# A change to a kernel

A Trainium2 kernel in raw Bass. Each change is traced through the code before it is run; then its result is given, and at the end why.

## The inputs

From the reference program:

~~~python
kernel_name = 'mk_metaformer_d2_conv_nchw256_64aa11'
~~~

The reference program's inputs, by name, type and shape:

~~~text
x: float32 [4, 256, 32, 32]
L0_conv_ln_g: float32 [256]
L0_conv_ln_b: float32 [256]
L0_conv_w_in: float32 [256, 1024]
L0_conv_w_conv: float32 [512, 1, 3, 3]
L0_conv_b_conv: float32 [512]
L0_conv_w_xproj: float32 [4, 48, 512]
L0_conv_w_dt: float32 [4, 512, 16]
L0_conv_b_dt: float32 [4, 512]
L0_conv_A_log: float32 [4, 512, 16]
L0_conv_Ds: float32 [4, 512]
L0_conv_onorm_g: float32 [512]
L0_conv_onorm_b: float32 [512]
L0_conv_w_out: float32 [512, 256]
L0_ffn_Wr: float32 [256, 8]
L0_ffn_br: float32 [8]
L0_ffn_W1: float32 [8, 256, 256]
L0_ffn_b1: float32 [8, 256]
L0_ffn_g1: float32 [8, 256]
L0_ffn_be1: float32 [8, 256]
L0_ffn_m1: float32 [8, 256]
L0_ffn_v1: float32 [8, 256]
L0_ffn_W2: float32 [8, 256, 256]
L0_ffn_b2: float32 [8, 256]
L0_ffn_g2: float32 [8, 256]
L0_ffn_be2: float32 [8, 256]
L0_ffn_m2: float32 [8, 256]
L0_ffn_v2: float32 [8, 256]
L0_ffn_Wo: float32 [8, 256, 256]
L0_ffn_bo: float32 [8, 256]
L1_ffn_router_w: float32 [8, 256]
L1_ffn_w1: float32 [8, 682, 256]
L1_ffn_w2: float32 [8, 256, 682]
L1_ffn_w3: float32 [8, 682, 256]
~~~

## The kernel

This version passes the check below. Parts that the changes do not touch are left out, as marked.

~~~python
import concourse.bass as bass
from concourse import mybir
from contextlib import ExitStack
F32 = mybir.dt.float32
BF16 = mybir.dt.bfloat16
ALU = mybir.AluOpType
ACT = mybir.ActivationFunctionType
AX_X = mybir.AxisListType.X
P = 128
B, C, H, W = 4, 256, 32, 32
L = H * W
DI = 2 * C
DB = DI // P
NST = 16
NE = 8
R = C // 16
def front_stage(nc, x_d, win_d, lng_d, wconv_d, bconv_d, ident_d, xu_d, xc_d, sz_d):
# ... lines 18 to 24 left out
    with ExitStack() as ctx:
        def sb(name, shape, dt=F32):
            return ctx.enter_context(nc.sbuf_tensor("fr_" + name, shape, dt))
        def ps(name, shape):
            return ctx.enter_context(nc.psum_tensor("fr_" + name, shape, F32))
        def sem(name):
            s = ctx.enter_context(nc.semaphore("fr_" + name))
            numbers.append(s.num)
            return s
# ... lines 34 to 46 left out
        ident = sb("ident", [P, P])
# ... lines 48 to 80 left out
        def _(sp):
            for dst, s in ((win, win_d), (lng, lng_d), (wcv, wconv_d), (bcv, bconv_d), (ident, ident_d)):
# ... lines 83 to 251 left out
                pool.tensor_tensor(xu[:], x[:], u[:], ALU.add).then_inc(s_xu, 1)
            body(0)
            with pool.Fori(1, B) as i:
                body(i)
        @block.vector
        def _(dve):
            dve.sem_inc(s_xi, FREE)
            def centre(i, r, t):
                dve.wait_ge(s_mean, 2 * i + r + 1)
                for c in range(CB):
                    op = dve.tensor_tensor(halves(xm[:, c, :]), halves(t[:, c, :]), stp[:], ALU.subtract)
                op.then_inc(s_xm, 1)
            def rdev(i, r):
                dve.wait_ge(s_sd, 2 * i + r + 1)
                dve.reciprocal(rs[:], sd[:]).then_inc(s_rs, 1)
                dve.wait_ge(s_rs, 2 * i + r + 1)
                for t in range(L // P):
                    op = dve.tensor_scalar(dg[:, t, :], ident[:], rs[:, t:t + 1], None, ALU.mult)
                op.then_inc(s_dg, 1)
            def scale(i, r, t):
                dve.wait_ge(s_rb, 2 * i + r + 1)
                for c in range(CB):
                    op = dve.tensor_tensor(halves(t[:, c, :]), halves(xm[:, c, :]), stp[:], ALU.mult)
                op.then_inc(s_nrm, 1)
            def taps(i, lo, hi):
                for t in range(lo, hi):
                    for k in range(DVB):
                        shifted = xpad[:, PEB + k, t // 3:t // 3 + H, t % 3:t % 3 + W]
                        sums = cacc[:, k, :].rearrange("p (a b) -> p a b", b=W)
                        tap = wcv[:, PEB + k, t:t + 1]
                        if t == 0:
                            if k == 0:
                                dve.wait_ge(s_xi, 2 * DB * i + FREE)
                                dve.wait_ge(s_xc, XC * (i - 1) + FREE)
                            op = dve.tensor_scalar(sums, shifted, tap, None, ALU.mult)
                        else:
                            dve.wait_ge(s_tap, 9 * DVB * (i - 1) + DVB * (t - 1) + k + 1)
                            op = dve.scalar_tensor_tensor(out=sums, in0=shifted, scalar=tap, in1=sums,
                                                          op0=ALU.mult, op1=ALU.add)
                        op.then_inc(s_tap, 1)
            def body(i, front, conv):
                if not front:
                    taps(i, 0, 9)
                    return
                centre(i, 0, x)
                if conv:
                    taps(i, 0, 3)
                rdev(i, 0)
                scale(i, 0, u)
                if conv:
                    taps(i, 3, 4)
                centre(i, 1, u)
                if conv:
                    taps(i, 4, 9)
                rdev(i, 1)
                scale(i, 1, xn)
                dve.wait_ge(s_nrm, 2 * i + 2)
                for c in range(CB):
                    dve.tensor_scalar(xn[:, c, :], xn[:, c, :], lng[:, c, 0:1], lng[:, c, 1:2],
                                      ALU.mult, ALU.add).then_inc(s_xn, 1)
                for v in range(2 * DB):
                    d, h = v // 2, v % 2
                    dve.wait_ge(s_pxi, 2 * DB * i + v + 1)
                    dve.tensor_copy(xpad[:, d, 1 + h * (H // 2):1 + (h + 1) * (H // 2), 1:1 + W],
                                    xip[:].rearrange("p (a b) -> p a b", b=W)).then_inc(s_xi, 1)
            dve.memset(xpad[:], 0.0).then_inc(s_pad, 1)
            dve.wait_ge(s_w, 16 * 5)
            for c in range(PEB):
                for t in range(9):
                    op = dve.tensor_scalar(dconv[:, c, t, :], ident[:], wcv[:, c, t:t + 1], None, ALU.mult)
            op.then_inc(s_dcv, 1)
            dve.wait_ge(s_pad, 1)
            rounds(dve, body)
    return range(min(numbers), max(numbers) + 1)
def scan_stage(nc, xc_d, wx_d, wdt_d, bdt_d, alog_d, ds_d, ident_d, rows_d, turn_d, ysum_d):
    KORDER = (0, 2, 1, 3)
    IMG = 16
    NG = B * IMG
    NK = NG // DB
    NU = NG * NST
# ... lines 332 to 343 stand in the diff
            return ctx.enter_context(nc.sbuf_tensor("sc_" + name, shape, dt))
        def ps(name, shape):
            return ctx.enter_context(nc.psum_tensor("sc_" + name, shape, F32))
        def sem(name):
            s = ctx.enter_context(nc.semaphore("sc_" + name))
            numbers.append(s.num)
            return s
        src = sb("src", [P, SRC, L])
        yacc = sb("yacc", [P, TB, DI])
        wx = sb("wx", [P, 2, DB, ROWS])
        wdt = sb("wdt", [ROWS, 2, DI])
        bdt = sb("bdt", [P, 4, DB])
        nega = sb("nega", [P, 4, DB, NST])
        ds4 = sb("ds4", [P, DB, 4])
        dsum = sb("dsum", [P, DB])
        skip = sb("skip", [P, DB, P])
# ... lines 360 to 366 stand in the diff
        brow = sb("brow", [P, NV, L])
        crow = sb("crow", [P, CRING, L])
        da = sb("da", [P, DAS, L])
        dbx = sb("dbx", [P, DBXS, L])
        hst = sb("hst", [P, HS, L])
        hc = sb("hc", [P, HCS, L])
        yps = ps("yps", [P, TB, P])
        ring = ps("ring", [P, TILES3, L])
        s_w, s_yst, s_cst, s_aexp = sem("weights_in"), sem("y_stored"), sem("consts"), sem("a_exp")
        s_out, s_back = sem("half_sum_out"), sem("half_sum_turned")
        s_src = [sem(f"src_in{i}") for i in range(SRC)]
        s_b = [sem(f"b_row_in{i}") for i in range(NV)]
        s_c = [sem(f"c_row_in{i}") for i in range(CRING)]
        s_xp, s_xd, s_row, s_btp, s_bt, s_tab = (sem("xproj"), sem("xdbl"), sem("rows_stored"), sem("b_turn_psum"),
# ... lines 381 to 386 stand in the diff
        def info(g):
            return g // IMG, KORDER[g % IMG // DB], g % DB
        def unit(U):
            return U // NST, U % NST
        def is_v(U):
            return U % NST in VN
        def vrank(U):
            return U // NST * NV + sum(n < U % NST for n in VN)
        def grank(U):
            return U // NST * NGN + sum(n < U % NST for n in GN)
        def wait_hc(eng, U):
            if is_v(U):
                eng.wait_ge(s_hv, vrank(U) + 1)
            else:
                eng.wait_ge(s_hg, grank(U) + 1)
        def drained(eng, g):
            b, gs = g // IMG, g % IMG
            if gs < DB:
                eng.wait_ge(s_dra, DB * b + gs + 1)
            else:
                eng.wait_ge(s_drd, (IMG - DB) * b + gs - DB + 1)
        def halves(ap):
            return ap.rearrange("p (h l) -> p h l", h=2)
        events = {}
        def hand_out(key, released_by, count):
            events[key] = (len(events), released_by, count)
        for h in range(2):
            hand_out(("xproj", 0, h), s_xd, h + 1)
        hand_out(("bt", 0), s_bt, 1)
        hand_out(("dt", 0), s_rl, 1)
        hand_out(("ut", 0), s_ut, 1)
        for U in range(-2, NU):
            if U + 2 < NU:
                if is_v(U + 2):
                    hand_out(("x", U + 2), s_hv, vrank(U + 2) + 1)
                else:
                    hand_out(("x", U + 2), s_h, U + 3)
            g, n = unit(U)
            if U >= 0 and g + 1 < NG:
                if n == DT_AT:
                    hand_out(("dt", g + 1), s_rl, g + 2)
                if n == TURN_AT:
                    hand_out(("ut", g + 1), s_ut, g + 2)
                if g % DB == 2 and g + 2 < NG:
                    kq = g // DB + 1
                    if kq % 2 == 0 and n in XP_AT:
                        h = XP_AT.index(n)
                        hand_out(("xproj", kq // 2, h), s_xd, kq + h + 1)
                    if n == BT_AT:
                        hand_out(("bt", kq), s_bt, kq + 1)
        order = list(events)
        def tile(*key):
            return ring[:, events[key][0] % TILES3, :]
        def wait_tile(eng, *key):
            at = events[key][0] - TILES3
            if at >= 0:
                _, released_by, count = events[order[at]]
                eng.wait_ge(released_by, count)
        block = ctx.enter_context(nc.Block())
        @block.sync
        def _(sp):
            for dst, s in ((wx, wx_d), (wdt, wdt_d), (bdt, bdt_d), (nega, alog_d), (ds4, ds_d), (ident, ident_d)):
                sp.dma_start(dst[:], s).then_inc(s_w, 16)
            def source_in(g):
                b, k, c = info(g)
                sp.dma_start(src[:, g % SRC, :], xc_d[b, k % 2, :, c, :]).then_inc(s_src[g % SRC], 16)
            def rows_out(pq):
                sp.wait_ge(s_xd, 2 * pq + 2)
                for m in range(2):
                    sp.dma_start(rows_d[pq % 2, m], xdbl[MEMBER * m:MEMBER * m + 2 * NST, :]).then_inc(s_row, 16)
            def row(kq, r):
                return rows_d[kq // 2 % 2, kq % 2, r:r + 1, :].to_broadcast([P, L])
            def b_row(kq, v):
                sp.dma_start(brow[:, v, :], row(kq, VN[v])).then_inc(s_b[v], 16)
            def columns(rows, w):
                return rows.rearrange("(h t w) d -> w h t d", h=H, w=4)[w]
            def store(b):
                for w in range(4):
                    sp.dma_start(columns(ysum_d[b], w), yacc[w * W:(w + 1) * W]).then_inc(s_yst, 16)
            for g in range(SRC):
                source_in(g)
            rows_out(0)
            sp.wait_ge(s_row, 32)
            for v in range(NV):
                b_row(0, v)
            for U in range(NU):
                g, n = unit(U)
                b, k, c = info(g)
                kq, gs = g // DB, g % IMG
                if n == 0 and g >= 1 and g + SRC - 1 < NG:
                    sp.wait_ge(s_dtx, g)
                    sp.wait_ge(s_ns, NST * (g - 1) + 1)
                    if g >= 3 and (g + SRC - 1) % DB == 0:
                        sp.wait_ge(s_xp, 2 * ((g - 1) // PAIR) + 2)
                    source_in(g + SRC - 1)
                if n == 6 and gs == 0 and b > 0:
                    drained(sp, g - 1)
                    store(b - 1)
                if n == 6 and gs == 2 * DB:
                    drained(sp, g - 1)
                    sp.dma_start(turn_d.rearrange("(t p) d -> p t d", p=P), yacc[:]).then_inc(s_out, 16)
                if n == 10 and gs == 2 * DB:
                    sp.wait_ge(s_out, 16 * (b + 1))
                    for w in range(4):
                        sp.dma_start(yacc[w * W:(w + 1) * W], columns(turn_d, w)).then_inc(s_back, 16)
                if U >= CRING:
                    wait_hc(sp, U - CRING)
                sp.dma_start(crow[:, U % CRING, :], row(kq, NST + n)).then_inc(s_c[U % CRING], 16)
                if g % PAIR == PAIR - 2 and n == NST - 1 and kq + 1 < NK:
                    rows_out((kq + 1) // 2)
                if g % PAIR == PAIR - 1 and n == 0 and kq + 1 < NK:
                    sp.wait_ge(s_row, 32 * ((kq + 1) // 2 + 1))
                done = U - CRING - 1
                if done >= 0 and done // NST % DB == 3 and is_v(done) and done // NST + 1 < NG:
                    sp.wait_ge(s_db, vrank(done) + 1)
                    b_row(done // NST // DB + 1, VN.index(done % NST))
            drained(sp, NG - 1)
            store(B - 1)
            sp.wait_ge(s_yst, 64 * B)
        @block.tensor
        def _(pe):
            def xproj(pq, h, blocks):
                if blocks[0] == 0:
                    wait_tile(pe, "xproj", pq, h)
                out = tile("xproj", pq, h)[0:ROWS, 0:L // 2]
                for c in blocks:
                    i = PAIR * pq + c
                    pe.wait_ge(s_src[i % SRC], 16 * (i // SRC + 1))
                    mm = pe.matmul(out, wx[:, pq % 2, c, :], halves(src[:, i % SRC, :])[:, h, :],
                                   start=(c == 0), stop=(c == DB - 1))
                if blocks[-1] == DB - 1:
                    mm.then_inc(s_xp, 1)
            def turn_b(kq):
                wait_tile(pe, "bt", kq)
                pe.wait_ge(s_xd, 2 * (kq // 2) + 2)
                out = tile("bt", kq)
                rows = slice(MEMBER * (kq % 2), MEMBER * (kq % 2) + NST)
                for t in range(TB):
                    mm = pe.transpose(out[:, t * NST:(t + 1) * NST], xdbl[rows, t * P:(t + 1) * P], ident[rows, rows])
                mm.then_inc(s_btp, 1)
            def dt_rows(g):
                pq, m, c = g // PAIR, g // DB % 2, g % DB
                rows = slice(MEMBER * m + 2 * NST, MEMBER * m + 2 * NST + R)
                wait_tile(pe, "dt", g)
                pe.wait_ge(s_xd, 2 * pq + 2)
                for h in range(2):
                    mm = pe.matmul(halves(tile("dt", g))[:, h, :], wdt[rows, pq % 2, c * P:(c + 1) * P],
                                   halves(xdbl[rows, :])[:, h, :], start=True, stop=True)
                mm.then_inc(s_dtp, 1)
            def turn_u(g):
                wait_tile(pe, "ut", g)
                pe.wait_ge(s_dtx, g + 1)
                out = tile("ut", g)
                for t in range(TB):
                    mm = pe.transpose(out[:, t * P:(t + 1) * P], dtx[:, g % 2, t * P:(t + 1) * P], ident[:])
# ... lines 542 to 555 stand in the diff
                for t in range(TB):
                    pe.matmul(yps[:, t, :], src[:, g % SRC, t * P:(t + 1) * P], skip[:, c, :],
                              start=(t % 4 == 0), stop=False, skip_group_check=True)
            def nsum(U):
                g, n = unit(U)
                _, k, _ = info(g)
                if n == 0:
                    if g > 0:
                        drained(pe, g - 1)
                    if k == 0:
                        skip_term(g)
                wait_hc(pe, U)
                for t in range(TB):
                    mm = pe.matmul(yps[:, t, :], hc[:, U % HCS, t * P:(t + 1) * P], ident[:],
                                   start=(n == 0 and k != 0 and t % 4 == 0), stop=(n == NST - 1),
                                   is_transpose=True, skip_group_check=True)
                mm.then_inc(s_ns, 1)
            pe.wait_ge(s_w, 16 * 6)
            xproj(0, 0, range(DB))
            xproj(0, 1, range(DB))
            turn_b(0)
            dt_rows(0)
            turn_u(0)
            pe.wait_ge(s_cst, 3)
            for U in range(-2, NU + 2):
                g, n = unit(U)
                if U >= 2 and not is_v(U - 2):
                    nsum(U - 2)
                if U + 2 < NU and not is_v(U + 2):
                    inputs(U + 2)
                if 1 <= U <= NU and is_v(U - 1):
                    nsum(U - 1)
                if U >= 0 and g + 1 < NG:
                    if n == DT_AT:
                        dt_rows(g + 1)
                    if n == TURN_AT:
                        turn_u(g + 1)
                    if g % PAIR == PAIR - 2 and g + 2 < NG:
                        for h in range(2):
                            if n in (XP_AT[h], XP_AT[h] + 1):
                                part = n - XP_AT[h]
                                xproj(g // PAIR + 1, h, range(part * DB // 2, (part + 1) * DB // 2))
                    if g % DB == 2 and g + 2 < NG:
                        if n == BT_AT:
                            turn_b(g // DB + 1)
        @block.scalar
        def _(act):
            act.preload_act_table_set("natural_log_exp_and_others")
            act.wait_ge(s_w, 16 * 6)
            act.activation(nega[:], nega[:], ACT.Exp).then_inc(s_aexp, 1)
            def xdbl_copy(pq, h):
                act.wait_ge(s_xp, 2 * pq + h + 1)
                if pq > 0:
                    act.wait_ge(s_dtp, PAIR * pq)
                    act.wait_ge(s_row, 32 * pq)
                    act.wait_ge(s_btp, 2 * pq)
                act.activation(halves(xdbl[:])[:, h, :], tile("xproj", pq, h)[0:ROWS, 0:L // 2],
                               ACT.Copy).then_inc(s_xd, 1)
# ... lines 614 to 625 stand in the diff
                        act.wait_ge(s_fl, grank((DB * kq - 1) * NST + n) + 1)
                op = act.activation(table[:, r, t, :], ident[:], ACT.Identity, scale=bt[:, kq % 2, t, n:n + 1])
                if t == TB - 1:
                    op.then_inc(s_tab, 1)
            def softplus(g):
                _, k, c = info(g)
                bias = bdt[:, k, c:c + 1]
                a, r, pre = dtx[:, g % 2, :], dt[:, g % 2, :], tile("dt", g)
                act.wait_ge(s_dtp, g + 1)
                if g >= 2:
                    act.wait_ge(s_db, NV * (g - 1))
                    act.wait_ge(s_utp, g - 1)
                    act.wait_ge(s_da, NST * (g - 1))
                act.activation(a, pre, ACT.Abs, bias=bias).then_inc(s_ab, 1)
                act.activation(r, pre, ACT.Relu, bias=bias).then_inc(s_rl, 1)
            def softplus_exp(g):
                a = dtx[:, g % 2, :]
                act.wait_ge(s_ab, g + 1)
                act.activation(a, a, ACT.Exp, scale=-1.0).then_inc(s_e, 1)
            def softplus_ln(g):
                a = dtx[:, g % 2, :]
                act.wait_ge(s_e, g + 1)
                act.activation(a, a, ACT.Ln, bias=1.0).then_inc(s_ln, 1)
            def ut_copy(g):
                act.wait_ge(s_utp, g + 1)
                if g >= 2:
                    act.wait_ge(s_fl, NGN * (g - 1))
                act.activation(ut[:, g % 2].rearrange("p t d -> p (t d)"), tile("ut", g), ACT.Copy).then_inc(s_ut, 1)
            def decay(U):
                g, n = unit(U)
                _, k, c = info(g)
                act.wait_ge(s_dt, g + 1)
                if is_v(U):
                    wait_tile(act, "x", U)
                    out = tile("x", U)
                else:
                    r = grank(U)
                    if r >= DAS:
                        q, m = divmod(r - DAS, NGN)
# ... lines 665 to 670 stand in the diff
                    act.wait_ge(s_yst, 64 * b)
                act.wait_ge(s_ns, NST * (g + 1))
                act.activation(yacc[:, :, c * P:(c + 1) * P], yps[:], ACT.Copy).then_inc(s_dra, 1)
            xdbl_copy(0, 0)
            xdbl_copy(0, 1)
            bt_copy(0)
            softplus(0)
            softplus_exp(0)
            softplus_ln(0)
            for o in range(4 * TB):
                table_op(0, o)
            act.wait_ge(s_cst, 2)
            ut_copy(0)
            for U in range(-2, NU):
                if U + 2 < NU:
                    decay(U + 2)
                if U < 0:
                    continue
                g, n = unit(U)
                b, k, c = info(g)
                if n == 1 and g > 0 and (g - 1) % IMG < DB:
                    drain(g - 1)
                if g + 1 < NG:
                    if n == DT_AT + 1:
                        softplus(g + 1)
                    if n == DT_AT + 2:
                        softplus_exp(g + 1)
                    if n == DT_AT + 3:
                        softplus_ln(g + 1)
                    if n == TURN_AT + 1:
                        ut_copy(g + 1)
                    if c == 2 and g + 2 < NG:
                        if g % PAIR == PAIR - 2 and n - 2 in XP_AT:
# ... lines 704 to 716 stand in the diff
            def deltas(g):
                pool.wait_ge(s_ln, g + 1)
                pool.wait_ge(s_rl, g + 1)
                d, x = dt[:, g % 2, :], dtx[:, g % 2, :]
                pool.tensor_tensor(d, d, x, ALU.add).then_inc(s_dt, 1)
                pool.wait_ge(s_dt, g + 1)
                pool.wait_ge(s_src[g % SRC], 16 * (g // SRC + 1))
                pool.tensor_tensor(x, d, src[:, g % SRC, :], ALU.mult).then_inc(s_dtx, 1)
            def inputs(U):
                g, n = unit(U)
                v = VN.index(n)
                r = vrank(U)
                pool.wait_ge(s_dtx, g + 1)
                pool.wait_ge(s_b[v], 16 * (g // DB + 1))
                if r >= DBXS:
                    q, m = divmod(r - DBXS, NV)
                    pool.wait_ge(s_h, NST * q + VN[m] + 1)
                pool.tensor_tensor(dbx[:, r % DBXS, :], dtx[:, g % 2, :], brow[:, v, :], ALU.mult).then_inc(s_db, 1)
            def outputs(U):
                pool.wait_ge(s_h, U + 1)
                pool.wait_ge(s_c[U % CRING], 16 * (U // CRING + 1))
                if U >= HCS:
                    pool.wait_ge(s_ns, U - HCS + 1)
                pool.tensor_tensor(hc[:, U % HCS, :], hst[:, grank(U) % HS, :], crow[:, U % CRING, :],
                                   ALU.mult).then_inc(s_hg, 1)
            deltas(0)
            for U in range(-2, NU + 1):
                if 0 <= U + 2 < NU and is_v(U + 2):
                    inputs(U + 2)
                if U >= 1 and not is_v(U - 1):
                    outputs(U - 1)
                g, n = unit(U)
                if U >= 0 and g + 1 < NG and n == DELTA_AT:
                    deltas(g + 1)
        @block.vector
        def _(dve):
            dve.wait_ge(s_w, 16 * 6)
            dve.tensor_reduce(dsum[:], ds4[:], AX_X, ALU.add).then_inc(s_cst, 1)
            dve.wait_ge(s_aexp, 1)
            dve.tensor_scalar(nega[:], nega[:], -1.0, None, ALU.mult).then_inc(s_cst, 1)
            dve.wait_ge(s_cst, 1)
            for c in range(DB):
                op = dve.tensor_scalar(skip[:, c, :], ident[:], dsum[:, c:c + 1], None, ALU.mult)
            op.then_inc(s_cst, 1)
            def scan(U):
                g, n = unit(U)
                _, k, _ = info(g)
                def ordered(ap):
                    return ap if k < 2 else ap[:, ::-1]
                dve.wait_ge(s_da, U + 1)
                if is_v(U):
                    r = vrank(U)
                    dve.wait_ge(s_db, r + 1)
                    out, decay, inputs = tile("x", U), tile("x", U), dbx[:, r % DBXS, :]
                else:
                    r = grank(U)
                    dve.wait_ge(s_fl, r + 1)
                    if r >= HS:
                        dve.wait_ge(s_hg, r - HS + 1)
                    out, decay, inputs = hst[:, r % HS, :], da[:, r % DAS, :], tile("x", U)
                dve.tensor_tensor_scan(ordered(out), ordered(decay), ordered(inputs), 0.0,
                                       ALU.mult, ALU.add).then_inc(s_h, 1)
            def outputs(U):
                dve.wait_ge(s_h, U + 1)
                dve.wait_ge(s_c[U % CRING], 16 * (U // CRING + 1))
                if U >= HCS:
                    dve.wait_ge(s_ns, U - HCS + 1)
                dve.tensor_tensor(hc[:, U % HCS, :], tile("x", U), crow[:, U % CRING, :], ALU.mult).then_inc(s_hv, 1)
            def drain(g):
                b, _, c = info(g)
                gs = g % IMG
                dve.wait_ge(s_ns, NST * (g + 1))
                if gs < 2 * DB:
                    dve.wait_ge(s_dra, DB * b + c + 1)
                elif gs < 3 * DB:
                    dve.wait_ge(s_back, 64 * (b + 1))
                else:
                    drained(dve, g - DB)
                out = yacc[:, :, c * P:(c + 1) * P]
                dve.tensor_tensor(out, yps[:], out, ALU.add).then_inc(s_drd, 1)
# ... lines 797 to 805 left out
def mix_stage(nc, ysum_d, sz_d, xu_d, on_d, wout_d, ident, wr_d, br_d, x1, tn, w0, w0t):
    CB = C // P
    TB = L // P
    VT = 2 * DB
    with ExitStack() as ctx:
        def sb(name, shape, dt=F32):
            return ctx.enter_context(nc.sbuf_tensor("mx_" + name, shape, dt))
        def ps(name, shape):
            return ctx.enter_context(nc.psum_tensor("mx_" + name, shape, F32))
        def sem(name):
            return ctx.enter_context(nc.semaphore("mx_" + name))
# ... lines 817 to 875 left out
        def _(pe):
            def turns(i):
                for v in range(VT):
# ... lines 879 to 882 left out
                    for t in range(TB // 2):
                        mm = pe.transpose(tps[:, v % 2, t * P:(t + 1) * P],
                                          y[:, i % 2, h * (TB // 2) + t, c * P:(c + 1) * P], ident[:])
                    mm.then_inc(s_yt, 1)
            def project(i):
                pe.wait_ge(s_xu, 16 * i + 16)
                for t in range(TB):
# ... lines 890 to 896 left out
                    for c in range(CB):
                        mm = pe.matmul(outp[:, t, c * P:(c + 1) * P], xu[:, c, t * P:(t + 1) * P], ident[:],
                                       start=False, stop=True, is_transpose=True, skip_group_check=True)
                    mm.then_inc(s_out, 1)
            def turn_back(i):
                pe.wait_ge(s_tnt, TB * (i + 1))
                for u in range(2 * CB):
# ... lines 904 to 906 left out
                    for t in range(TB // 2):
                        mm = pe.transpose(tbp[:, u % 2, t * P:(t + 1) * P],
                                          tnt[:, h * (TB // 2) + t, c * P:(c + 1) * P], ident[:])
# ... lines 910 to 926 left out
            for t in range(TB):
                mm = pe.transpose(tps[0:NE, t // 4, t % 4 * P:(t % 4 + 1) * P], w0[:, t, :], ident[:])
            mm.then_inc(s_wt, 1)
        @block.scalar
        def _(act):
# ... lines 932 to 934 left out
            def affine(i):
                if i > 0:
                    act.wait_ge(s_yg, VT * i)
                for v in range(VT):
                    c = v % DB
                    act.wait_ge(s_yt, VT * i + v + 1)
                    act.activation(part(ya, v), tps[:, v % 2, :], ACT.Identity, scale=ong[:, c, 0:1],
# ... lines 942 to 1052 left out
def soft_stage(nc, w1_d, w2_d, wo_d, bn_d, bo_d, tn, x1, w0, w0t, cleared_d, x2_d):
# ... lines 1054 to 1061 left out
    with ExitStack() as ctx:
        def sb(name, shape, dt=F32):
            return ctx.enter_context(nc.sbuf_tensor("so_" + name, shape, dt))
        def ps(name, shape):
            return ctx.enter_context(nc.psum_tensor("so_" + name, shape, F32))
        def sem(name):
            return ctx.enter_context(nc.semaphore("so_" + name))
# ... lines 1069 to 1180 left out
        def _(act):
# ... lines 1182 to 1193 left out
            def relu1(s, e):
                act.wait_ge(s_pb, 2 * s + 2)
                for o in range(CB):
# ... lines 1197 to 1200 left out
                    for out in (h1f[:, o, :], h1[:, e % 2, 0, o, :]):
                        op = act.activation(out, ap[:, o, :], ACT.Relu, scale=bns[:, 0, col:col + 1],
                                            bias=bnt[:, 0, col:col + 1])
                    op.then_inc(s_h1, 1)
            def relu2(s, e):
                act.wait_ge(s_py, 2 * s + 2)
                for o in range(CB):
                    col = e * CB + o
                    act.wait_ge(s_pb, 2 * s + o + 1 + 4)
                    act.activation(h2[:, e % 2, o, :], bp[:, o, :], ACT.Relu, scale=bns[:, 1, col:col + 1],
# ... lines 1211 to 1296 left out
def dct_stage(nc, dctw_d, dcth_d, x2_d, g_d, rw_d, lower_d, ident, x1, tokens, gates, ranks):
    CB = C // P
    TB = L // P
    HB = TB // 2
    with ExitStack() as ctx:
        def sb(name, shape, dt=F32):
            return ctx.enter_context(nc.sbuf_tensor("dc_" + name, shape, dt))
        def ps(name, shape):
            return ctx.enter_context(nc.psum_tensor("dc_" + name, shape, F32))
        def sem(name):
            return ctx.enter_context(nc.semaphore("dc_" + name))
# ... lines 1308 to 1364 left out
        def _(pe):
# ... lines 1366 to 1381 left out
            def route(i):
                for u in range(2 * CB):
# ... lines 1384 to 1387 left out
                    for t in range(HB):
                        mm = pe.transpose(tnp[:, u % 2, t * P:(t + 1) * P],
                                          tokens[:, i * TB + h * HB + t, c * P:(c + 1) * P], ident[:])
# ... lines 1391 to 1408 left out
        def _(act):
# ... lines 1410 to 1412 left out
            def normalise(i):
                act.wait_ge(s_nm[0], i + 1)
                for t in range(TB):
                    if i > 0 and t % HB == 0:
                        act.wait_ge(s_wp, 2 * (i - 1) + t // HB + 1)
                    act.activation(v[:, t, :], x1[:, i * TB + t, :], ACT.Identity, scale=rs[:, 0, t:t + 1],
# ... lines 1419 to 1425 left out
            def token(i):
                act.wait_ge(s_nm[1], i + 1)
                for t in range(TB):
                    act.activation(tokens[:, i * TB + t, :], x1[:, i * TB + t, :], ACT.Identity,
                                   scale=rs[:, 1, t:t + 1], bias=nm[:, 1, t:t + 1]).then_inc(s_tok, 1)
# ... lines 1431 to 1549 left out
TILES = TOP * B * L // SLOT_TILE + NE
def dispatch_stage(nc, table_d, upper_d, tokens, gates, ranks, slots, weight_rows, gsel, sorted_d):
    TB, FULL = TOKEN_BLOCKS, B * L // SLOT_TILE
    with ExitStack() as ctx:
        def sb(name, shape, dt=F32):
            return ctx.enter_context(nc.sbuf_tensor("di_" + name, shape, dt))
        def ps(name, shape):
            return ctx.enter_context(nc.psum_tensor("di_" + name, shape, F32))
        def sem(name):
            return ctx.enter_context(nc.semaphore("di_" + name))
        table = sb("table", [P, FULL + TILES + 1])
# ... lines 1561 to 1575 left out
        before = ps("before", [P, TB, NE])
# ... lines 1577 to 1582 left out
        def _(sp):
            sp.dma_start(table[:], table_d).then_inc(s_t, 16)
# ... lines 1585 to 1603 left out
        def _(dve):
# ... lines 1605 to 1609 left out
            starts = spread(table[:, 0:FULL], 1, [P, NE, FULL])
            numbers = spread(table[:, FULL:FULL + TILES], 2, [P, TILES, NE])
# ... lines 1612 to 1647 left out
            dve.tensor_scalar(weight_rows[:], owner[:], table[:, FULL + TILES:], None, ALU.add).then_inc(s_g, 1)
            dve.wait_ge(s_g, 5)
def moe_stage(nc, w13_d, w2_d, sorted_d, ident, weight_rows, y_d):
# ... lines 1651 to 1662 left out
    with ExitStack() as ctx:
        def sb(name, shape, dt=F32):
            return ctx.enter_context(nc.sbuf_tensor("mo_" + name, shape, dt))
        def ps(name, shape):
            return ctx.enter_context(nc.psum_tensor("mo_" + name, shape, F32))
        def sem(name):
            return ctx.enter_context(nc.semaphore("mo_" + name))
# ... lines 1670 to 1746 left out
        def _(pe):
            def turn(t, j, r):
                pe.wait_ge(s_xr[j], 16 * r + 16)
                wait(pe, s_xlo, t)
                for c in range(CB):
                    for h in range(NB):
                        mm = pe.transpose(tp[:, c, h * P:(h + 1) * P], xr[j][:, h, c * P:(c + 1) * P], ident[:])
# ... lines 1754 to 1862 left out
def combine_stage(nc, ident, x1, slots, gsel, y_d, out_d):
    CB = C // P
    TB = L // P
    QB = TB // 2
    with ExitStack() as ctx:
        def sb(name, shape, dt=F32):
            return ctx.enter_context(nc.sbuf_tensor("co_" + name, shape, dt))
        def sem(name):
            return ctx.enter_context(nc.semaphore("co_" + name))
# ... lines 1872 to 1895 left out
        def _(pe):
            for q in range(2 * B):
                if q >= 2:
                    pe.wait_ge(s_xo, q - 1)
                for j in range(QB):
                    t = QB * q + j
                    pe.wait_ge(s_acc, t + 1)
                    for c in range(CB):
                        out = tp[:, q % 2, c, j * P:(j + 1) * P]
                        pe.matmul(out, x1[:, t, c * P:(c + 1) * P], ident[:], start=True, stop=False,
                                  is_transpose=True, skip_group_check=True)
                        mm = pe.matmul(out, acc[:, t % TB, c * P:(c + 1) * P], ident[:], start=False, stop=True,
# ... lines 1908 to 1910 left out
        def _(act):
            for t in range(TOKEN_BLOCKS):
# ... lines 1913 to 1915 left out
                act.activation(acc0[:, t % TB, :], y[:, t, 0, :], ACT.Copy, scale=gsel[:, 0, t:t + 1]).then_inc(s_a0, 1)
# ... lines 1917 to 1937 left out
def whole_program(nc, a, out_d):
# ... lines 1939 to 1943 left out
    rows_d = nc.dram_tensor("scratch_rows", [2, 2, 2 * NST, L], F32, kind="Internal").ap()
# ... lines 1945 to 1953 left out
    with ExitStack() as ctx:
        def sb(name, shape, dt=F32, within=ctx):
            return within.enter_context(nc.sbuf_tensor("keep_" + name, shape, dt))
        T = B * L
        ident = sb("identity", [P, P])
        x1 = sb("residual", [P, TOKEN_BLOCKS, C])
        s_ident = ctx.enter_context(nc.semaphore("identity_in"))
        with nc.Block() as block:
            @block.sync
            def _(sp):
                sp.dma_start(ident[:], a["identity"]).then_inc(s_ident, 16)
# ... lines 1965 to 1968 left out
        with ExitStack() as layer0:
# ... lines 1970 to 1972 left out
            mix_stage(nc, ysum_d, sz_d, xu_d, a["onorm"], a["w_out"], ident, a["Wr"], a["br"], x1, tn, w0, w0t)
# ... lines 1974 to 1977 left out
        with ExitStack() as routing:
# ... lines 1979 to 1981 left out
            dct_stage(nc, a["dct_w"], a["dct_h"], x2_d, g_d, a["router_w"], a["lower"], ident, x1, tokens, gates, ranks)
            dispatch_stage(nc, a["routing_table"], a["upper"], tokens, gates, ranks, slots, weight_rows, gsel, sorted_d)
        moe_stage(nc, a["w13"], a["w2"], sorted_d, ident, weight_rows, y_d)
        combine_stage(nc, ident, x1, slots, gsel, y_d, out_d)
# ... lines 1986 to 1993 left out
def scan_layout(w_xproj, w_dt, b_dt, A_log, Ds):
    import numpy as np
    member = 64
    t = w_xproj.reshape(2, 2, R + 2 * NST, DB, P).transpose(4, 1, 3, 0, 2)
    wx = np.zeros((P, 2, DB, 2, member), np.float32)
    wx[..., :2 * NST], wx[..., 2 * NST:2 * NST + R] = t[..., R:], t[..., :R]
    wx = wx.reshape(P, 2, DB, 2 * member)[..., :member + 2 * NST + R]
    wdt = np.zeros((2, member, 2, DI), np.float32)
    wdt[:, 2 * NST:2 * NST + R] = w_dt.reshape(2, 2, DI, R).transpose(0, 3, 1, 2)
    wdt = wdt.reshape(2 * member, 2, DI)[:member + 2 * NST + R]
    bdt = b_dt.reshape(4, DB, P).transpose(2, 0, 1)
    alog = A_log.reshape(4, DB, P, NST).transpose(2, 0, 1, 3)
# ... lines 2006 to 2077 left out
~~~

## The check

Each version is built for the chip and then run in the instruction-level simulator with its race detector on. The run must end, and the outputs must be finite and agree with the reference within bounds. A version can fail by a data race, a semaphore race, a deadlock, NaN or inf, wrong values, a read of memory that it has not written, or a refusal by the build. The simulator fills memory that was never written with NaN and refuses most reads of bytes that still belong to an earlier tile.

## Change 1, to the kernel above

~~~diff
--- before.py
+++ after.py
@@ -332,12 +332,15 @@
     TB = L // P
     VN = (2, 5, 7, 10, 13, 15)
     GN = tuple(n for n in range(NST) if n not in VN)
-    NV, NGN = len(VN), len(GN)
+    SN = (11, 14)
+    TN = tuple(n for n in GN if n not in SN)
+    NV, NGN, NS, NT = len(VN), len(GN), len(SN), len(TN)
+    AHEAD = 10
     CRING, SRC, DAS, DBXS, HS, HCS, TILES3 = 4, 6, 2, 2, 3, 4, 3
     MEMBER = 64
     ROWS = MEMBER + 2 * NST + R
     PAIR = 2 * DB
-    DT_AT, DELTA_AT, TURN_AT, XP_AT, BT_AT, TAB_AT, TAB_SPAN = 1, 6, 10, (3, 6), 12, 3, 25
+    DT_AT, DELTA_AT, TURN_AT, XP_AT, BT_AT, TAB_AT, TAB_SPAN = 1, 6, 10, (3, 6), 12, 3, 20
     with ExitStack() as ctx:
         numbers = []
         def sb(name, shape, dt=F32):
@@ -360,7 +363,8 @@
         ident = sb("ident", [P, P])
         xdbl = sb("xdbl", [ROWS, L])
         bt = sb("bt", [P, 2, TB, NST])
-        table = sb("table", [P, NGN, TB, P])
+        table = sb("table", [P, NT, TB, P])
+        su = sb("su", [P, NS, TB, P])
         dt = sb("dt", [P, 2, L])
         dtx = sb("dtx", [P, 2, L])
         ut = sb("ut", [P, 2, TB, P])
@@ -381,6 +385,7 @@
                                                  sem("b_turned"), sem("tables"))
         s_dtp, s_ab, s_rl, s_e, s_ln = sem("dt_pre"), sem("dt_abs"), sem("dt_relu"), sem("dt_exp"), sem("dt_ln")
         s_dt, s_dtx, s_utp, s_ut = sem("dt"), sem("dtx"), sem("u_turn_psum"), sem("u_turned")
+        s_su = sem("u_scaled")
         s_da, s_db, s_fl, s_h, s_ns = sem("da"), sem("dbx_by_gpsimd"), sem("dbx_by_tensor"), sem("scanned"), sem("nsum")
         s_hv, s_hg = sem("hc_by_vector"), sem("hc_by_gpsimd")
         s_dra, s_drd = sem("drained_by_scalar"), sem("drained_by_vector")
@@ -542,14 +547,21 @@
                 mm.then_inc(s_utp, 1)
             def inputs(U):
                 g, n = unit(U)
-                r = GN.index(n)
-                pe.wait_ge(s_ut, g + 1)
-                pe.wait_ge(s_tab, g // DB * NGN + r + 1)
-                wait_tile(pe, "x", U)
                 out = tile("x", U)
-                for t in range(TB):
-                    mm = pe.matmul(out[:, t * P:(t + 1) * P], ut[:, g % 2, t, :], table[:, r, t, :],
-                                   start=True, stop=True)
+                if n in SN:
+                    s = SN.index(n)
+                    pe.wait_ge(s_su, NS * g + s + 1)
+                    wait_tile(pe, "x", U)
+                    for t in range(TB):
+                        mm = pe.transpose(out[:, t * P:(t + 1) * P], su[:, s, t, :], ident[:])
+                else:
+                    r = TN.index(n)
+                    pe.wait_ge(s_ut, g + 1)
+                    pe.wait_ge(s_tab, g // DB * NT + r + 1)
+                    wait_tile(pe, "x", U)
+                    for t in range(TB):
+                        mm = pe.matmul(out[:, t * P:(t + 1) * P], ut[:, g % 2, t, :], table[:, r, t, :],
+                                       start=True, stop=True)
                 mm.then_inc(s_fl, 1)
             def skip_term(g):
                 _, _, c = info(g)
@@ -614,12 +626,12 @@
             def bt_copy(kq):
                 act.wait_ge(s_btp, kq + 1)
                 if kq >= 2:
-                    act.wait_ge(s_tab, NGN * (kq - 1))
+                    act.wait_ge(s_tab, NT * (kq - 1))
                 act.activation(bt[:, kq % 2].rearrange("p t n -> p (t n)"), tile("bt", kq)[:, 0:TB * NST],
                                ACT.Copy).then_inc(s_bt, 1)
             def table_op(kq, o):
                 r, t = o // TB, o % TB
-                n = GN[r]
+                n = TN[r]
                 if t == 0:
                     act.wait_ge(s_bt, kq + 1)
                     if kq > 0:
@@ -665,6 +677,17 @@
                         act.wait_ge(s_h, NST * q + GN[m] + 1)
                     out = da[:, r % DAS, :]
                 act.activation(out, dt[:, g % 2, :], ACT.Exp, scale=nega[:, k, c, n:n + 1]).then_inc(s_da, 1)
+            def scaled(g, s, t):
+                n = SN[s]
+                if t == 0:
+                    act.wait_ge(s_ut, g + 1)
+                    act.wait_ge(s_bt, g // DB + 1)
+                    if g > 0:
+                        act.wait_ge(s_fl, grank((g - 1) * NST + n) + 1)
+                op = act.activation(su[:, s, t, :], ut[:, g % 2, t, :], ACT.Identity,
+                                    scale=bt[:, g // DB % 2, t, n:n + 1])
+                if t == TB - 1:
+                    op.then_inc(s_su, 1)
             def drain(g):
                 b, _, c = info(g)
                 if b > 0 and c == 0:
@@ -704,13 +727,16 @@
                             xdbl_copy(g // PAIR + 1, XP_AT.index(n - 2))
                         if n == BT_AT + 1:
                             bt_copy(g // DB + 1)
-                if U < NGN - 4:
+                for s in range(NS):
+                    if 0 <= n - SN[s] + AHEAD < TB:
+                        scaled(g, s, n - SN[s] + AHEAD)
+                if U < NT - 4:
                     for o in range((4 + U) * TB, (5 + U) * TB):
                         table_op(0, o)
                 if U >= 3 * NST:
                     kq, step = divmod(U + NST - TAB_AT, DB * NST)
                     if kq < NK and step < TAB_SPAN:
-                        for o in range(step * NGN * TB // TAB_SPAN, (step + 1) * NGN * TB // TAB_SPAN):
+                        for o in range(step * NT * TB // TAB_SPAN, (step + 1) * NT * TB // TAB_SPAN):
                             table_op(kq, o)
         @block.gpsimd
         def _(pool):
~~~

### Trace

**1. Hunks in order.**
- Constants: SN=(11,14). GN=(0,1,3,4,6,8,9,11,12,14), so TN=(0,1,3,4,6,8,9,12), NGN=10, NT=8, NS=2, AHEAD=10. TAB_SPAN goes from 25 to 20.
- SBUF: `table` shrinks from NGN to NT slots, and `su` [P,2,8,128] is added.
- Semaphore: `s_su` is added.
- PE `inputs`: n in SN transposes `su`. Other n use the table with `NT` counts and an index in TN.
- `bt_copy` and `table_op`: NT and TN replace NGN and GN.
- ACT `scaled` is new. It reads `ut` and `bt` and writes `su`.
- ACT loop: calls to `scaled`, and new table bounds.

**2. Space and names.** A slot of table or su is 8*128*4 = 4096 bytes. Table goes from 40960 to 32768 and su adds 8192, so the net change is zero. PSUM is unchanged: the ring has three 4 KiB tiles (6 banks) and yps has 2 banks. `s_su` goes through `sem`, which appends it to `numbers`, and its final value is 128.

**3. Arithmetic.** The old path multiplies lhsT=ut[l,d] by diag(b[l]), giving out[d,l]=u*b. The new path has su[l,d]=ut[l,d]*bt[l], with `scale=bt[:, g // DB % 2, t, n:n + 1]` a [P,1] pointer, and then transposes it into out[:, t*P:(t+1)*P] = [d,l]. The n is SN[s], and kq=g//DB is the same column that the table used. Identity, in and out are all fp32, which suits a PE transpose to PSUM. Nothing accumulates in those columns, so the has_written bits have no effect here. The values match.

**4. When does `scaled` run?** t = n-SN[s]+10 must be in 0..7. For s=0, n runs 1..8. For s=1, n runs 4..11. Every t is met once per g, and t=7 increments at n=8 (s=0) and n=11 (s=1). Counts for g=0 are 1 and 2, for g=30 they are 61 and 62, and for g=63 they are 127 and 128. PE waits `NS * g + s + 1`, which is the same sequence. The increment sits on the eighth ACTIVATE, and the Trainium skill's page on PSUM states that the ScalarE queue is strict FIFO, so the seven before it are covered.

**5. Reads inside `scaled`.** At t=0 it waits `s_ut` >= g+1 and `s_bt` >= g//DB+1. ut_copy(g) ran at n=11 of g-1 (or before the loop for g=0). bt_copy(kq) ran at n=13 of the group with g%4==2 before (or before the loop for kq=0). Both increments come earlier on ACT, so neither self-wait can block, and both give a completed write before the read.

**6. Overwriting `su`.** The t=0 wait is `s_fl` >= grank((g-1)*16+n)+1. For n=11, seven GN members lie below, so the value is 10(g-1)+8. For n=14 it is 10(g-1)+10. PE increments s_fl once per non-v unit in U order, on both branches, so those counts are exactly the transposes that read su[:,0] and su[:,1] for g-1. The reader is closed.

**7. Overwriting `ut` and `bt` while ACT reads them.** ut_copy(g) waits `s_fl` >= NGN*(g-1), which includes unit 14 of g-2. That transpose waited for s_su=2(g-2)+2, hence every scaled(g-2) read is finished. At n=11, ut_copy(g+1) writes the other half from scaled(g,1,7). bt_copy(kq) waits `s_btp` >= kq+1. PE reaches turn_b(kq) in g=4(kq-1)+2, long after waiting on s_su for all groups of kq-2, so that wait covers the reads. Its table readers are covered by `NT * (kq - 1)`.

**8. Table schedule.** Step 0 falls at g=4kq-1, n=3, with 64/20=3.2 operations per step. Starts o=8r fall in steps 0,2,5,7,10,12,15,17, that is n=3,5,8,10,13,15, then 2 and 4 of g=4kq. Each waits s_fl for TN[r]=0,1,3,4,6,8,9,12 of g=4kq-1, which PE issued at n-2. All of those are behind ACT's place, so no wait looks forward. Completion is in steps 2,4,7,9,12,14,17,19, so n=5,7,10,12,15, then 1,4,6 of g=4kq. PE needs tables 0 and 1 at n=14 and 15 of 4kq-1, and tables 2..7 at n=1,2,4,6,7,10. Every table is finished in time. `s_tab` rises in r order, 8 per kq, matching `g // DB * NT + r + 1`.

**9. Start-up.** 32 operations build r=0..3, then U=0..3 build r=4..7 (n=6,8,9,12), which PE needs at U=4,6,7,10. For kq=1, step 0 is at U=51, past the `U >= 3 * NST` gate. All 64 operations are covered.

**10. Can PE and ACT wait on each other through su?** PE at n=9 issues inputs(11) and needs ACT step n=8. There, decay(10) takes the tile three events back. In the groups where xproj h1 is handed out, the order is x8, xproj h1, x9, x10, so it waits for scan 8, whose input PE issued at n=6. xdbl_copy at n=8 needs xproj parts from PE n=6 and 7. PE at n=12 needs ACT step n=11: decay(13) waits the tile of x11 (order x11, x12, ut, x13), hence scan 11, fed at PE n=9. ut_copy(g+1) needs turn_u at PE n=10. No edge points forward. Drain at n=1 needs nsum(15) of g-1, issued at PE n=0 and independent of this group's su. Table waits are behind too, by step 8.

**11. Ring tile handling for 11 and 14.** `wait_tile(pe, "x", U)` still precedes the eight transposes, and scan reads after `s_fl` >= r+1. The dropped direct `s_ut` and `s_tab` waits guarded ut and table, which this branch does not read. Events are unchanged.

**12. Weighing.** No fault was found in counts, capacity or ordering. The riskiest new access is the reuse of `su` by ACT while PE transposes it, closed by `act.wait_ge(s_fl, grank((g - 1) * NST + n) + 1)`. Next is the wait on s_su at PE n=9 and n=12, which has one step of slack. The forecast is that the version passes.

Verdict before the run: it passes the check (chance of passing: 93 in 100).

### Result

The version passed the check.

## Why change 1 passed

A near version deadlocked:

~~~text
DeadlockException: Deadlock detected!
simulate(): machine quiescent with 5 timeline(s) still parked — deadlock:
  Core 0: PE waits for ACT, ACT waits for PE.
  The program has branches, so an instruction said to be still to come may never run.
  Core 0: PE is stuck at I-5090 (EventSemaphore, just before kernel.py:563): sc_tables (Sem155) is 15 and must be >= 16. ACT I-21866 (Activation, kernel.py:639) would add 1, but comes 5 instructions after I-21861, where ACT is stuck; 112 more instructions would add to it.
[cut]
~~~

From that version to this one:

~~~diff
--- before.py
+++ after.py
@@ -341,5 +341,5 @@
     ROWS = MEMBER + 2 * NST + R
     PAIR = 2 * DB
-    DT_AT, DELTA_AT, TURN_AT, XP_AT, BT_AT, TAB_AT, TAB_SPAN = 1, 6, 10, (3, 6), 12, 3, 25
+    DT_AT, DELTA_AT, TURN_AT, XP_AT, BT_AT, TAB_AT, TAB_SPAN = 1, 6, 10, (3, 6), 12, 3, 20
     with ExitStack() as ctx:
         numbers = []
~~~

The place most likely to break is the last table of a group, r=7 (n=12). PE waits for it in `inputs` at step n=10, before `turn_u(g + 1)` in the same step.

The near version has `TAB_SPAN` 25. Its 64 table operations then end in step 24, operations 61 to 63, which is ACT n=11 of g=4kq. For kq=1 that is g=4. There ACT first meets `ut_copy(g + 1)`, whose `act.wait_ge(s_utp, g + 1)` needs the `turn_u` that PE has not reached. PE waits for `g // DB * NT + r + 1` = 16 and `sc_tables` is 15. The message names PE's wait. It places the missing increment 5 instructions after ACT's stuck one, which likely is this wait: then come the copy, one `scaled` and three table operations.

With 20, 3.2 operations per step put operation 63 in step 19, n=6 of g=4kq, ahead of PE's n=10. In the kernel before the change, 80 operations over 25 steps finished the n=12 table (index 8) at n=9 and the n=14 table at n=11, ahead of PE's n=10 and n=12. The rule comes from the code: each in-order stream must issue an increment before any wait that the waiter can satisfy only after its own wait for that increment.

On a chip. No chip run of this version is shown, and a pass in the simulator leaves that open.

The trace in hindsight. Step 8 decided it. Recounted, the eight tables finish at n=5, 7, 10, 12, 15 of g=4kq-1 and n=1, 4, 6 of g=4kq, and PE needs the last at n=10. Step 10 has the other half of the near version's cycle: "`ut_copy(g+1)` needs turn_u at PE n=10". Step 12 ranked reuse of `su` as riskiest; its closing wait holds, with counts 10(g-1)+8 and 10(g-1)+10. The near run shows that the table deadline was the one close by. The pass settles the doubts on deadlock and on the transposed values in the simulator.

To carry over. When a change drops items from a table spread over steps, recompute the step in which each remaining item finishes against the step where PE waits for it. Include any wait the producer meets first in that step which PE can satisfy only afterwards.
